# A change to a kernel

A Trainium2 kernel in raw Bass. Each change is traced through the code before it is run; then its result is given, and at the end why.

## The inputs

From the reference program:

~~~python
kernel_name = 'mk_decoder_preln_d1_seqx_r4_e0f460'
~~~

The reference program's inputs, by name, type and shape:

~~~text
x: float32 [16, 256, 512]
ctx_2048: float32 [16, 256, 512]
L0_attn_q_w: float32 [512, 512]
L0_attn_q_b: float32 [512]
L0_attn_k_w: float32 [512, 512]
L0_attn_k_b: float32 [512]
L0_attn_v_w: float32 [512, 512]
L0_attn_v_b: float32 [512]
L0_attn_o_w: float32 [512, 512]
L0_attn_o_b: float32 [512]
L0_xattn_ssm_kernel: float32 [32, 512]
L0_xattn_D: float32 [32]
L0_ffn_w_gate_up: float32 [2816, 512]
L0_ffn_w_down: float32 [512, 1408]
~~~

## The kernel

This version passes the check below. Parts that the changes do not touch are left out, as marked.

~~~python
from contextlib import ExitStack
import concourse.bass as bass
from concourse import mybir
F32 = mybir.dt.float32
F32R = mybir.dt.float32r
F16 = mybir.dt.float16
BF16 = mybir.dt.bfloat16
ALU = mybir.AluOpType
ACT = mybir.ActivationFunctionType
AX_X = mybir.AxisListType.X
P = 128
B, S, D = 16, 256, 512
TT, DT = S // P, D // P
H, HD = 16, 32
HPT = P // HD
# ... lines 16 to 18 left out
VW = HD + 1
# ... lines 20 to 28 left out
I_FF = 1408
CH = [(0, 512), (512, 512), (1024, 384)]
IT = I_FF // P
QMAX, EPS_Q = 127.0, 1e-8
FAR = 3.0e38
UP = 64.0
MAGIC = 1.5 * 2.0 ** 23
def reached(eng, sem, value):
    if not isinstance(value, int) or value > 0:
        eng.wait_ge(sem, value)
# ... lines 39 to 46 left out
ROUND = [("QK", 0, 1, 0, 1), ("QK", 1, 1, 2, 3), ("QK", 2, 1, 4, 5), ("QK", 3, 1, 6, 7), ("A", 0, -1, 8, 8), ("V", 0, 1, 8, 9),
         ("A", 1, -1, 10, 10), ("V", 1, 1, 10, 11), ("X", 0, 2, 12, 12), ("X", 1, 2, 13, 13),
         ("O", 0, -1, 13, 14), ("O", 1, -1, 14, 15)]
G = 3
JOBS0 = ([("X", m, 0, 0, 0) for m in range(TT)] + [("QK", m, 0, 0, 0) for m in range(DT)]
         + [("V", m, 0, 0, 0) for m in range(TT)] + [("X", m, 1, 0, 0) for m in range(TT)])
# ... lines 53 to 70 stand in the diff
        return size(JOBS0) + sum(size(round_jobs(k)) for k in range(i))
    return i * size(ROUND) + (count_before(LOOP0, size) - LOOP0 * size(ROUND))
# ... lines 73 to 92 stand in the diff
    def rows(self, u):
# ... lines 94 to 104 stand in the diff
    def target(self, u, b, nb):
        w, n, _ = UNITS[u]
# ... lines 107 to 117 stand in the diff
                                     apply_absolute_value=True).then_inc(self.max_done, 1)
    def find_scales(self, dve, u):
        cols = self.columns(u)
        dve.wait_ge(self.max_done, u + 1)
        self.nc.vector.tensor_scalar(self.scale[:, cols], self.maxima[:, cols], 1.0 / QMAX, EPS_Q, ALU.mult,
                                     ALU.max).then_inc(self.scale_done, 1)
        dve.wait_ge(self.scale_done, u + 1)
        self.nc.vector.reciprocal(self.inv[:, cols], self.scale[:, cols]).then_inc(self.inv_done, 1)
    def scale_rows(self, act, u):
        w, _, k = UNITS[u]
        rows, inv = self.rows(u), self.inv[:, self.columns(u)]
        act.wait_ge(self.inv_done, u + 1)
        for n in range(k):
            part = rows[:, n * D:(n + 1) * D] if w == 1 else rows
            ins = self.nc.scalar.activation(part, part, ACT.Copy, bias=MAGIC, scale=inv[:, n:n + 1])
        ins.then_inc(self.scaled, 1)
    def turn_rows(self, pe, u, b, nb, bank, eye_f):
        pe.wait_ge(self.scaled, u + 1)
        rows = self.rows(u)
        for t in range(nb):
            mm = self.nc.tensor.transpose(bank[:, t * P:(t + 1) * P], rows[:, (b + t) * P:(b + t + 1) * P], eye_f[:])
        return mm
def decoder(nc, x, ctxr, kerpad, dvec, wqT, wkT, wvT, woT, bq, bk, bv, bo, w1, w2, eye, anti, mask, out):
# ... lines 141 to 143 left out
    with ExitStack() as top:
        eye_f = top.enter_context(nc.sbuf_tensor("eye_f", [P, P], F32))
        eye_b = top.enter_context(nc.sbuf_tensor("eye_b", [P, P], BF16))
        sd = nc.dram_tensor("w_scales", (2 * N_W1 + DT, P), F32, kind="Internal").ap()
        half_neg2 = top.enter_context(nc.sbuf_tensor("half_neg2", [P, 1], F32))
        eps2 = top.enter_context(nc.sbuf_tensor("eps2", [P, 1], F32))
        wqkv = top.enter_context(nc.sbuf_tensor("wqkv", [P, 6, DT, D], F16))
        x_all = top.enter_context(nc.sbuf_tensor("x_all", [P, 4 * TT, D], F32))
        kv_0 = top.enter_context(nc.sbuf_tensor("kv0", [P, 2, 2, PM, PAIRS * HB], F16))
        w1T = wqkv[:].rearrange("p a t d -> p (a t d)").bitcast(BF16)[:, 0:DT * 2 * I_FF].rearrange("p (t d) -> p t d", t=DT)
# ... lines 154 to 160 stand in the diff
            sp.dma_start(toep, windows).then_inc(toep_loaded[p], 16)
            sp.dma_start(kv.rearrange("p g a m c -> p g (a m c)"),
                         kvd[bass.ds(h * 2, 2)].rearrange("g p c -> p g c")).then_inc(kv_loaded[p], 16)
        with ExitStack() as ctx:
            attention(nc, ctx, x, wqT, wkT, wvT, woT, bq, bk, bv, bo, w1, W, eye, mask, x1d, eye_f, eye_b, wqkv, x_all,
# ... lines 166 to 168 left out
def attention(nc, ctx, x, wqT, wkT, wvT, woT, bq, bk, bv, bo, w1, W, eye, mask, x1d, eye_f, eye_b, wqkv, x_all,
              ctxr, kerpad, dvec, kvd, tapd, half_neg2, eps2, first_conv):
    sb = lambda n, s, d: ctx.enter_context(nc.sbuf_tensor(n, s, d))
    ps = lambda n, s, d: ctx.enter_context(nc.psum_tensor(n, s, d))
    sem = lambda n: ctx.enter_context(nc.semaphore(n))
# ... lines 174 to 184 left out
    raw = [W.raw[n % 2][:] for n in range(4)]
# ... lines 186 to 222 left out
    w_split = sem("w_split")
# ... lines 224 to 236 left out
    g_full = sem("g_full")
    g_hi = sem("g_hi")
    g_free = sem("g_free")
    stacked = [sem(f"stacked{j}") for j in range(HPT)]
# ... lines 241 to 255 left out
    kv_stored = [sem(f"kv_stored{p}") for p in range(2)]
    taps_in, taps_made, taps_high, taps_low, taps_stored = (
# ... lines 258 to 266 stand in the diff
        rows = slice(HD * j, HD * j + HD)
        for r, (q, k) in enumerate(((q_hi, k_hi), (q_hi, k_lo), (q_lo, k_hi))):
            yield q_st[p][HD * r:HD * r + HD, j], q[p][rows]
            yield k_st[p][HD * r:HD * r + HD, j], k[p][rows]
    with nc.Block() as block:
        @block.sync
        def _(sp):
            def load(i):
                alone(sp, started)
                reached(sp, xn_done, i * TT)
                sp.dma_start(x_in[:], x[bass.ds(i, 1)].rearrange("a (t p) d -> p (a t) d", p=P)).then_inc(x_loaded, 16)
            def load_weights(n, w):
                reached(sp, w_split, n - 1)
                sp.dma_start(raw[n], w.rearrange("(t p) o -> p t o", p=P)).then_inc(w_in[n], 16)
            def stack(i, p, j):
# ... lines 282 to 285 left out
                for dst, src in stack_parts(p, j):
                    sp.dma_start(dst, src).then_inc(stacked[j], 16)
            def residual(i):
                sp.dma_start(x_res[:], x[bass.ds(i, 1)].rearrange("a (t p) d -> p (a t) d", p=P)).then_inc(res_loaded, 16)
            def store(i, done):
                alone(sp, started)
                sp.wait_ge(g_free, done)
# ... lines 293 to 315 left out
            sp.wait_ge(g_free, 1 + max(n for n, j in enumerate(JOBS0) if j[0] == "QK"))
            for j in range(HPT):
                stack(0, 0, j)
            def body(i, p):
                jobs = round_jobs(i)
# ... lines 321 to 330 stand in the diff
                    for half in range(2):
                        sp.wait_ge(kv_stored[half], 16)
# ... lines 333 to 339 left out
                if has(jobs, "QK"):
                    k = 1 + max(n for n, j in enumerate(jobs) if j[0] == "QK")
                    if not isinstance(i, int):
                        sp.lower_val((i + 1) * (6 * 16))
                    alone(sp, started)
# ... lines 345 to 363 stand in the diff
                    stack(i + 1, 1 - p, 3)
                store_pairs(i, 1)
# ... lines 366 to 372 stand in the diff
            sp.wait_ge(taps_low, 1)
            sp.dma_start(tapd, tap_s[:]).then_inc(taps_stored, 16)
# ... lines 375 to 379 left out
            for i in range(LOOP1, B):
                body(i, i % 2)
            store_pairs(B - 1, 2)
            store_pairs(B - 1, 3)
            store(B - 1, jobs_before(B) + len(JOBS_END))
            sp.wait_ge(taps_stored, 16)
# ... lines 386 to 393 stand in the diff
            nc.gpsimd.memset(eps2[:], EPS_LN)
            nc.gpsimd.memset(tap_f[:, TAPS - 1:TAPS], 0.0)
# ... lines 396 to 398 left out
            def norm(i):
# ... lines 400 to 402 left out
                nc.gpsimd.tensor_tensor(mean_n[:], mv[:, :, 0], minus_one[:], ALU.mult).then_inc(mean_done, 1)
# ... lines 404 to 406 left out
                nc.gpsimd.tensor_tensor(shift[:], mean_n[:], rstd[:], ALU.mult).then_inc(shift_done, 1)
            def value_bias(i, p, g):
                pool.wait_ge(att_done, i * HPT + g + 1)
# ... lines 410 to 413 left out
            def pairs(i, k):
# ... lines 415 to 419 left out
                nc.gpsimd.tensor_tensor(f[:, :, 4 * w:], c[:, :, 0:w // 2], c[:, :, w // 2:w], ALU.mult).then_inc(kv_made, 1)
            def pairs_low(i, k):
                pool.wait_ge(kv_high, i * 4 + k + 1)
                nc.gpsimd.tensor_tensor(kv_s[k % 2][:, 1], kv_f[k % 2][:], kv_s[k % 2][:, 0], ALU.subtract).then_inc(kv_low, 1)
# ... lines 424 to 428 left out
            nc.gpsimd.tensor_tensor(tap_s[:, 1], tap_f[:], tap_s[:, 0], ALU.subtract).then_inc(taps_low, 1)
            pool.wait_ge(small_in, 16 * SMALL)
            def body(i, p):
                jobs = round_jobs(i)
# ... lines 433 to 461 left out
            pool.wait_ge(res_loaded, B * 16)
# ... lines 463 to 465 left out
        def _(pe):
# ... lines 467 to 469 left out
            def split3(dst, lhs, rhs, t0=0, t1=DT):
                for t in range(t0, t1):
# ... lines 472 to 474 left out
                    mm = nc.tensor.matmul(dst, al, bh, start=False, stop=t == DT - 1)
                return mm
            def job(i, p, n, k, jobs, step, bank, x_done):
                name, m, off, s0, s1 = jobs[k]
                if step == s0:
                    reached(pe, g_free, n - G + 1)
                if name == "X":
                    pe.wait_ge(xn_done, (i + off) * TT + m + 1)
# ... lines 483 to 490 stand in the diff
                        mm = nc.tensor.transpose(bank[:, t * P:(t + 1) * P], att[1 - p][:, m, t * P:(t + 1) * P], eye_f[:])
                    mm.then_inc(g_full, 1)
                if name == "QK":
                    q = (p + off) % 2
                    if step == s0 and m == 0:
                        pe.wait_ge(g_free, x_done)
                    both = [(0, 0), (1, 1)] if s0 == s1 else [(step - s0, step - s0)]
                    for w, side in both:
                        if off == 0 and m == 0:
                            pe.wait_ge(w_split, w + 1)
                        mm = split3(bank[:, side * S:(side + 1) * S],
                                    lambda t: (w_hi[w][:, t, m * P:(m + 1) * P], w_lo[w][:, t, m * P:(m + 1) * P]),
                                    lambda t: (xT_hi[q][:, t, :], xT_lo[q][:, t, :]))
                    if step == s1:
                        mm.then_inc(g_full, 1)
                if name == "V":
                    q = (p + off) % 2
                    mm = split3(bank[:], lambda t: (xT_hi[q][:, t, m * P:(m + 1) * P], xT_lo[q][:, t, m * P:(m + 1) * P]),
                                lambda t: (w_hi[2][:, t, :], w_lo[2][:, t, :]), *share(step, s0, s1))
                    if step == s1:
                        mm.then_inc(g_full, 1)
                if name == "O":
                    if step == s0:
                        a = max(a for a, j in enumerate(jobs[:k]) if j[0] == "A" and j[1] == m)
                        pe.wait_ge(g_free, n - k + a + 1)
                    mm = split3(bank[:], lambda t: (aT_hi[:, m, t, :], aT_lo[:, m, t, :]),
                                lambda t: (w_hi[3][:, t, :], w_lo[3][:, t, :]), *share(step, s0, s1))
                    if step == s1:
                        mm.then_inc(g_full, 1)
            def scores(hn, h, p):
                reached(pe, max_done, hn - 1)
                bank, (j, t) = s_ps[h % 2], divmod(h, HPT)
                if t == 0:
                    pe.wait_ge(stacked[j], (hn // H + 1) * (6 * 16) if isinstance(hn, int) else (hn - h) * 6 + 6 * 16)
                for q0, w, at in ((0, P, 0), (P, S, P)):
                    mm = nc.tensor.matmul(bank[:, at:at + w], q_st[p][:, j, t, q0:q0 + P], k_st[p][:, j, t, 0:w],
                                          start=True, stop=True)
                mm.then_inc(s_full, 1)
            def turn(hn, h):
                pe.wait_ge(exp_done, hn + 1)
                reached(pe, plo_done, hn - 1)
                for c in range(3):
                    mm = nc.tensor.transpose(t_ps[h % 2][:, c * P:(c + 1) * P], prob[h % 2][:, c * P:(c + 1) * P], eye_f[:])
                mm.then_inc(t_full, 1)
            def values(hn, h, gn, p):
# ... lines 536 to 539 left out
                for q, tiles in ((0, ((0, 0),)), (1, ((0, 1), (1, 2)))):
                    dst = bank[:, (q * HPT + h % HPT) * VW:(q * HPT + h % HPT + 1) * VW]
                    for kt, c in tiles:
# ... lines 543 to 546 left out
                        mm = nc.tensor.matmul(dst, pl, v_hi[p][:, kt, head, 0:VW], start=False, stop=last)
                mm.then_inc(pv_done, 1)
            pe.wait_ge(eye_in, 16)
            for k, j in enumerate(JOBS0):
                if j[0] == "V" and j[1] == 0:
                    pe.wait_ge(w_split, 3)
                job(0, 0, k, k, JOBS0, 0, g_ps[k % G], TT)
            pe.wait_ge(small_done, 1)
            def body(i, p):
                jobs, n0, bank0 = round_jobs(i), jobs_before(i), first_bank(i)
                first = isinstance(i, int) and i == 0
                if isinstance(i, int) and i == 1:
                    pe.wait_ge(w_split, 4)
                for s in range(H):
# ... lines 561 to 567 left out
                    if s == 3:
                        pe.wait_ge(g_free, n0 - 2)
# ... lines 570 to 580 left out
            for s in (H, H + 1, H + 2):
# ... lines 582 to 584 left out
                values(hn - 3, s - 3, (B - 1) * HPT + (s - 3) // HPT, 1)
            n0 = jobs_before(B)
            for k in range(len(JOBS_END)):
                job(B, 0, n0 + k, k, JOBS_END, 0, g_ps[(n0 + k) % G], None)
        @block.scalar
# ... lines 590 to 596 stand in the diff
                if name == "X":
                    ins = nc.scalar.copy(xT_hi[q][:, :, m * P:(m + 1) * P], bank[:].rearrange("p (t c) -> p t c", t=DT))
                if name == "A":
                    ins = nc.scalar.copy(aT_hi[:, m], bank[:].rearrange("p (t c) -> p t c", t=DT))
                if name == "QK":
                    nc.scalar.activation(q_hi[q][:, m, :], bank[:, 0:S], ACT.Identity, bias=bq_s[:, m:m + 1])
                    ins = nc.scalar.activation(k_hi[q][:, m, :], bank[:, S:2 * S], ACT.Identity, bias=bk_s[:, m:m + 1])
# ... lines 604 to 606 left out
            def normalise(i, after):
                act.wait_ge(shift_done, i + 1)
                reached(act, g_full, after)
                for t in range(TT):
                    nc.scalar.activation(x_n[:, t, :], x_in[:, t, :], ACT.Identity, bias=shift[:, t:t + 1],
                                         scale=rstd[:, t:t + 1]).then_inc(xn_done, 1)
            def exps(hn, h):
                act.wait_ge(max_done, hn + 1)
                reached(act, t_full, hn - 1)
                for t, (at, w) in enumerate(((0, P), (P, S))):
                    ins = nc.scalar.activation(prob[h % 2][:, at:at + w], masked[h % 2][:, at:at + w], ACT.Exp,
                                               bias=negmax[:, h % 2, t:t + 1], scale=-1.0)
# ... lines 619 to 627 left out
            def weights_high(n):
                act.wait_ge(w_in[n], 16)
                nc.scalar.activation(w_hi[n][:], raw[n], ACT.Copy, scale=W_SCALE[n]).then_inc(w_hi_done, 1)
            act.dma_start(eye_f[:], eye).then_inc(eye_in, 16)
            for dst, src in SMALLS:
                act.dma_start(dst, src).then_inc(small_in, 16)
# ... lines 634 to 648 left out
            def body(i, p):
                jobs, n0, bank0 = round_jobs(i), jobs_before(i), first_bank(i)
# ... lines 651 to 675 left out
            for i in range(LOOP1, B):
                body(i, i % 2)
            for s in (H, H + 1):
                prob_high((B - 1) * H + s - 2, s - 2)
            pairs_high(B - 1, 3)
# ... lines 681 to 687 stand in the diff
            def low(i, p, n, job, bank, h):
                name, m, off, _, _ = job
                q = (p + off) % 2
                if name == "O":
                    dve.wait_ge(g_full, n + 1)
                    dve.wait_ge(res_biased, i + off + 1)
# ... lines 694 to 704 stand in the diff
                    ins = nc.vector.tensor_tensor(xT_lo[q][:, :, m * P:(m + 1) * P], bank[:].rearrange("p (t c) -> p t c", t=DT),
                                                  xT_hi[q][:, :, m * P:(m + 1) * P], ALU.subtract)
                if name == "A":
                    ins = nc.vector.tensor_tensor(aT_lo[:, m], bank[:].rearrange("p (t c) -> p t c", t=DT),
                                                  aT_hi[:, m], ALU.subtract)
                if name == "QK":
                    nc.vector.scalar_tensor_tensor(out=q_lo[q][:, m, :], in0=bank[:, 0:S], scalar=bq_s[:, m:m + 1],
# ... lines 712 to 717 left out
                ins.then_inc(g_free, 1)
# ... lines 719 to 739 left out
            def prob_low(hn, h):
                dve.wait_ge(phi_done, hn + 1)
                nc.vector.tensor_tensor(pT_lo[h % 2][:], t_ps[h % 2][:, 0:PCOL], pT_hi[h % 2][:],
                                        ALU.subtract).then_inc(plo_done, 1)
            def divide(gn, g, p):
                dve.wait_ge(pv_done, (gn + 1) * HPT)
# ... lines 746 to 754 left out
            def weights_low(n):
                dve.wait_ge(w_hi_done, n + 1)
                nc.vector.scalar_tensor_tensor(out=w_lo[n][:], in0=raw[n], scalar=W_SCALE[n], in1=w_hi[n][:],
                                               op0=ALU.mult, op1=ALU.subtract).then_inc(w_split, 1)
# ... lines 759 to 777 left out
            def body(i, p):
                jobs, n0, h0, bank0 = round_jobs(i), jobs_before(i), hi_before(i), first_bank(i)
                first = isinstance(i, int) and i == 0
                for s in range(H + 1):
# ... lines 782 to 789 left out
                    for k, j in enumerate(jobs):
                        if j[4] == s - 1:
                            low(i, p, n0 + k, j, g_ps[(bank0 + k) % G], h0 + his(jobs, k))
                    if s < H and (s >= 2 or not first):
# ... lines 794 to 803 stand in the diff
                body(i, 0)
                body(i + 1, 1)
            for i in range(LOOP1, B):
                body(i, i % 2)
            for s in (H, H + 1):
                prob_low((B - 1) * H + s - 2, s - 2)
# ... lines 810 to 823 stand in the diff
    sem = lambda n: ctx.enter_context(nc.semaphore(n))
    w1T, w2T = W.w1T, W.w2T
    s1_b = sb("s1_b", [P, 2 * I_FF], F32)
    s2_b = sb("s2_b", [P, D], F32)
    s1_row, s2_row = sb("s1_row", [2 * N_W1, P], F32), sb("s2_row", [DT, P], F32)
# ... lines 829 to 835 left out
    turned, taken = [sem(f"turned{p}") for p in range(2)], [sem(f"taken{p}") for p in range(2)]
# ... lines 837 to 846 left out
        sem(n) for n in ("xc_done", "amax_done", "vmax_done", "vrec_done", "sx_done", "xmul_done", "xt_done", "xi_done"))
# ... lines 848 to 850 left out
        sem(n) for n in ("hmax3_done", "hmax_done", "sh_done", "shr_done", "shi_done"))
# ... lines 852 to 862 left out
    def load_res(sp, h):
        alone(sp, started)
        reached(sp, x2_done, h)
        for half in range(2):
            sp.dma_start(x_r[half * 64:half * 64 + 64, :], tokens(x1d, h, half)).then_inc(res_in, 16)
# ... lines 868 to 875 stand in the diff
    qT = [sb(f"qT{p}", [P, LT, 2, WRAP * HB], F32) for p in range(2)]
    prod = [sb(f"prod{p}", [P, 2, HJ * HJ * HB], F32) for p in range(2)]
# ... lines 878 to 894 left out
    hiT = sb("hiT", [P, IT, P], BF16)
    hmax3 = sb("hmax3", [P, len(CH)], F32)
    hmax, sh = sb("hmax", [P, 1], F32), sb("sh", [P, 1], F32)
    sh_rec, sh_inv = sb("sh_rec", [P, 1], F32), sb("sh_inv", [P, 1], F32)
    x2_held = sb("x2_held", [P, D], F32)
# ... lines 900 to 915 stand in the diff
    y_ps = [ps(f"y_ps{p}", [P, 2, 512], F32) for p in range(2)]
# ... lines 917 to 922 stand in the diff
            body(r, r % 2)
        with eng.Fori(4, NH - 3, 2) as r:
# ... lines 925 to 929 left out
    with nc.Block() as block:
        @block.sync
        def _(sp):
            def body(r, p, loop=False):
                if live(r + 1, loop):
# ... lines 935 to 942 stand in the diff
                    load_scales(sp, 1)
                if live(r, loop) and not (isinstance(r, int) and r == 0):
                    load_res(sp, r)
# ... lines 946 to 954 left out
        def _(pe):
            def conv(h, p, lt, halves=(0, 1)):
# ... lines 957 to 961 left out
                for half in halves:
                    dst = y_ps[lt % 2][:, half, 0:PAIRS * HB]
                    for mt in range(lt + 1):
# ... lines 965 to 968 left out
                        mm = nc.tensor.matmul(dst, toep[p][:, 1, taps], c[:, 0, m], start=False, stop=mt == lt)
                if halves[-1] == 1:
                    mm.then_inc(y_full, 1)
            def queries(h):
                pe.wait_ge(xq_done, h + 1)
                reached(pe, x2_done, h - 1)
                reached(pe, down_done, h - 3)
                for t in range(LT):
                    mm = nc.tensor.transpose(a_ps[:, t * P:(t + 1) * P], x_q[:, t * P:(t + 1) * P], eye_f[:])
                mm.then_inc(qt_full, 1)
            def mixed(h, p):
# ... lines 980 to 982 left out
                for t in range(LT):
                    mm = nc.tensor.transpose(a_ps[:, t * P:(t + 1) * P], yT[p][:, t, :], eye_f[:])
                mm.then_inc(yt_full, 1)
            def hidden_turned(h, part):
# ... lines 987 to 991 left out
                bank, t0, n = TURN[part]
                for k in range(n):
                    mm = nc.tensor.transpose(bank[:, k * P:(k + 1) * P], hid_i[:, (t0 + k) * P:(t0 + k + 1) * P], eye_b[:])
                mm.then_inc(hi_full, 1)
            def tokens_turned(h):
                pe.wait_ge(xi_done, h + 1)
                reached(pe, hiT_done, h * 2 - 2)
                for t in range(DT):
                    mm = nc.tensor.transpose(b_ps[:, t * P:(t + 1) * P], x_i[:, t * P:(t + 1) * P], eye_b[:])
                mm.then_inc(xi_full, 1)
            def gate_up(h, c, sides=(0, 1)):
                at, w = CH[c]
                if c == 0 and sides[0] == 0:
                    pe.wait_ge(xiT_done, h + 1)
                for side, free in ((side, (gate_done, up_done)[side]) for side in sides):
# ... lines 1007 to 1009 left out
                    for t in range(DT):
                        mm = nc.tensor.matmul(f_ps[side][:, 0:w], xiT[:, t, :], w1T[:, t, side * I_FF + at:side * I_FF + at + w],
                                              start=t == 0, stop=t == DT - 1)
                    mm.then_inc(f_full, 1)
            def project_down(h, part):
                pe.wait_ge(hiT_done, h * 2 + part + 1)
                t0, n = TURN[part][1:]
                if part == 0:
                    pe.wait_ge(x2_done, min(h + 3, NH) if isinstance(h, int) else h + 3)
                    reached(pe, down_done, h)
                for t in range(t0, t0 + n):
# ... lines 1021 to 1047 stand in the diff
                if ffn_live:
                    gate_up(r - 2, 0, (0,))
                if conv_live:
                    conv(r, p, 1)
                weights(r, 2)
# ... lines 1053 to 1083 left out
        def _(act):
            def normalise(h, p):
                act.wait_ge(shift2_done, h + 1)
                reached(act, qt_full, h)
                nc.scalar.activation(x_q[:], x_ln[p][:], ACT.Identity, bias=shift2[:, 0:1], scale=rstd2[:, 0:1]).then_inc(xq_done, 1)
            def center(h, p):
                act.wait_ge(mv3_done, h + 1)
                nc.scalar.activation(x_c[:], x2[p][:], ACT.Identity, bias=mv3[:, 0:1], scale=-1.0).then_inc(xc_done, 1)
            def round_tokens(h):
                act.wait_ge(xmul_done, h + 1)
                nc.scalar.activation(x_t[:], x_c[:], ACT.Copy, bias=MAGIC, scale=x_mul[:, 0:1]).then_inc(xt_done, 1)
                act.wait_ge(xt_done, h + 1)
                reached(act, xi_full, h)
                nc.scalar.activation(x_i[:], x_t[:], ACT.Copy, bias=-MAGIC).then_inc(xi_done, 1)
            def round_hidden(h):
                def scaled(c):
                    at, w = CH[c]
                    if c == 0:
                        act.wait_ge(shi_done, h + 1)
                    nc.scalar.activation(hid_t[:, at:at + w], hid[:, at:at + w], ACT.Copy, bias=MAGIC,
                                         scale=sh_inv[:, 0:1]).then_inc(ht_done, 1)
                def whole(c):
                    at, w = CH[c]
                    act.wait_ge(ht_done, h * 3 + c + 1)
                    reached(act, hi_full, h * 2 - 1 if c == 2 else h * 2)
                    nc.scalar.activation(hid_i[:, at:at + w], hid_t[:, at:at + w], ACT.Copy, bias=-MAGIC).then_inc(hi_done, 1)
# ... lines 1110 to 1115 left out
            def hidden_out(h, part):
                act.wait_ge(hi_full, h * 2 + part + 1)
                reached(act, d_full, h)
                bank, t0, n = TURN[part]
                nc.scalar.copy(hiT[:, t0:t0 + n, :], bank[:, 0:n * P].rearrange("p (t c) -> p t c", t=n)).then_inc(hiT_done, 1)
# ... lines 1121 to 1131 left out
                nc.scalar.copy(xiT[:], b_ps[:, 0:D].rearrange("p (t c) -> p t c", t=DT)).then_inc(xiT_done, 1)
            def silus(h, p, c):
                at, w = CH[c]
# ... lines 1135 to 1155 stand in the diff
                nc.scalar.copy(x2_held[:], x2[p][:]).then_inc(hold_done, 1)
            def body(r, p, loop=False):
# ... lines 1158 to 1187 left out
        def _(pool):
# ... lines 1189 to 1205 left out
            def outs(h):
# ... lines 1207 to 1209 left out
                nc.gpsimd.tensor_tensor(y_out[:], down[:], x2_held[:], ALU.add).then_inc(out_done, 1)
            def hiddens(h, c):
# ... lines 1212 to 1215 left out
                nc.gpsimd.tensor_tensor(hid[:, at:at + w], silu[:, at:at + w], up[:, at:at + w], ALU.mult).then_inc(hid_done, 1)
            def first_norm(h):
# ... lines 1218 to 1223 left out
                nc.gpsimd.tensor_scalar(shift2[:], mv2[:, 0:1], rstd2[:, 0:1], -1.0, ALU.mult, ALU.mult).then_inc(shift2_done, 1)
# ... lines 1225 to 1248 left out
        def _(dve):
# ... lines 1250 to 1261 left out
            def products(h, p, lt):
# ... lines 1263 to 1280 left out
                nc.vector.tensor_tensor(o[:, :, 60 * HB:], y5, q[:, :, 0:w // 2], ALU.mult).then_inc(prod_done, 1)
# ... lines 1282 to 1286 left out
            def hidden_scale(h, p):
# ... lines 1288 to 1290 left out
                nc.vector.tensor_scalar(sh[:], hmax[:], sx[p][:, 0:1], QMAX * EPS_Q, ALU.mult, ALU.max).then_inc(sh_done, 1)
# ... lines 1292 to 1294 left out
                nc.vector.tensor_scalar(sh_inv[:], sx[p][:], sh_rec[:, 0:1], QMAX, ALU.mult, ALU.mult).then_inc(shi_done, 1)
# ... lines 1296 to 1303 left out
            def token_most(h):
                dve.wait_ge(amax_done, h + 1)
                dve.wait_ge(rstd3_done, h + 1)
                nc.vector.tensor_scalar(vmax[:], amax[:], rstd3[:, 0:1], QMAX * EPS_Q, ALU.mult, ALU.max).then_inc(vmax_done, 1)
            def token_scale(h, p):
                dve.wait_ge(vmax_done, h + 1)
                nc.vector.reciprocal(v_rec[:], vmax[:]).then_inc(vrec_done, 1)
                nc.vector.tensor_scalar(sx[p][:], vmax[:], 1.0 / QMAX, None, ALU.mult).then_inc(sx_done, 1)
                dve.wait_ge(vrec_done, h + 1)
                nc.vector.tensor_scalar(x_mul[:], rstd3[:], v_rec[:, 0:1], -QMAX, ALU.mult, ALU.mult).then_inc(xmul_done, 1)
            def down_scaled(h):
                dve.wait_ge(d_full, h + 1)
                reached(dve, out_done, h)
                nc.vector.scalar_tensor_tensor(out=down[:], in0=a_ps[:], scalar=sh[:, 0:1], in1=s2_b[:],
                                               op0=ALU.mult, op1=ALU.mult).then_inc(down_done, 1)
            def gates_scaled(h, c):
                at, w = CH[c]
                dve.wait_ge(f_full, h * 6 + 2 * c + 1)
                reached(dve, silu_done, h * 3 + c - 2)
                nc.vector.tensor_tensor(gate[:, at:at + w], f_ps[0][:, 0:w], s1_b[:, at:at + w], ALU.mult).then_inc(gate_done, 1)
            def ups_scaled(h, c):
                at, w = CH[c]
                dve.wait_ge(f_full, h * 6 + 2 * c + 2)
# ... lines 1327 to 1353 stand in the diff
                    dve.wait_ge(scales_in, 32)
                if conv_live:
                    products(r, p, 0)
                weights(r, 1)
# ... lines 1358 to 1409 left out
    T = lambda w: np.ascontiguousarray(w.T)
# ... lines 1411 to 1433 left out
~~~

## The check

Each version is built for the chip and then run in the instruction-level simulator with its race detector on. The run must end, and the outputs must be finite and agree with the reference within bounds. A version can fail by a data race, a semaphore race, a deadlock, NaN or inf, wrong values, a read of memory that it has not written, or a refusal by the build. The simulator fills memory that was never written with NaN and refuses most reads of bytes that still belong to an earlier tile.

## Change 1, to the kernel above

~~~diff
--- before.py
+++ after.py
@@ -53,18 +53,13 @@
 W_SCALE = (SCALE, 1.0, UP, UP)
 UNITS = [(1, n, 2) for n in range(0, 2 * 11, 2)] + [(2, n, 1) for n in range(DT)]
 N_W1 = 11
-EARLY = 4
-W_SLOT = (1, 2, 3, 4, 5, 6, 7, 9)
-UNIT_MAX = {(1, 7): 0, (1, 10): 1, (1, 12): 2, (1, 14): 3}
-UNIT_SCALE = {0: 0, 1: 1, 2: 2, 4: 3}
-ROUND_END = sorted(ROUND + [("W", k, B, at, at) for k, at in enumerate(W_SLOT)], key=lambda j: j[3])
-STEPS = [["T", 4], [5], [6], [7], [8], [9], [10], [11], [12], [13], ["T2", 14]]
+IN_ROUND, IN_TAIL = 5, 8
+UNIT_MAX = {2: 0, 5: 1, 8: 2, 11: 3, 14: 4}
+UNIT_SCALE = {4: 0, 7: 1, 10: 2, 13: 3, 16: 4}
 JOBS_END = [("A", 0, -1, 0, 0), ("A", 1, -1, 0, 0), ("O", 0, -1, 0, 0), ("O", 1, -1, 0, 0)]
 LOOP0, LOOP1 = 2, B - 2
 PAIRS_HIGH = (8, 12, 15, 3)
 def round_jobs(i):
-    if isinstance(i, int) and i == B - 1:
-        return [j for j in ROUND_END if j[0] == "W" or i + j[2] < B]
     return [j for j in ROUND if not isinstance(i, int) or 0 <= i + j[2] < B]
 def count_before(i, size):
     if isinstance(i, int):
@@ -73,20 +68,20 @@
 def jobs_before(i):
     return count_before(i, len)
 def hi_before(i):
-    return count_before(i, lambda jobs: sum(j[0] not in "OW" for j in jobs))
+    return count_before(i, lambda jobs: sum(j[0] != "O" for j in jobs))
 def first_bank(i):
     return jobs_before(i if isinstance(i, int) else LOOP0) % G
 def x_before(i):
     n_o = 2 if not isinstance(i, int) or i > 1 else 0
     return jobs_before(i) - n_o
 class Weights:
-    def __init__(self, nc, top, w1T, w2T):
+    def __init__(self, nc, top, w1T, w2T, x_all):
         sem = lambda n: top.enter_context(nc.semaphore(n))
-        self.nc, self.w1T, self.w2T = nc, w1T, w2T
+        self.nc, self.w1T, self.w2T, self.x_all = nc, w1T, w2T, x_all
         self.maxima, self.scale, self.inv = (
             top.enter_context(nc.sbuf_tensor(n, [P, 2 * N_W1 + DT], F32)) for n in ("w_max", "w_scale", "w_inv"))
         self.raw = [top.enter_context(nc.sbuf_tensor(f"w_raw{p}", [P, DT, D], F32)) for p in range(4)]
-        self.loaded = [sem(f"w_loaded{g}") for g in range(6 + DT)]
+        self.loaded = [sem(f"w_loaded{u}") for u in range(len(UNITS))]
         self.max_done, self.scale_done, self.inv_done, self.scaled = (
             sem(n) for n in ("w_max_done", "w_scale_done", "w_inv_done", "w_scaled"))
         self.down = []
@@ -94,11 +89,9 @@
         w, n, k = UNITS[u]
         if w == 2:
             return self.down[n]
-        buf = self.raw[(n // DT) % 4] if n < 4 * DT else self.raw[n // DT - 4]
-        return buf[:, n % DT:n % DT + k, :].rearrange("p k d -> p (k d)")
-    def group(self, u):
-        w, n, _ = UNITS[u]
-        return n // DT if w == 1 else 6 + n
+        return self.home(u).rearrange("p k d -> p (k d)")
+    def home(self, u):
+        return self.raw[u // 2][:, u % 2 * 2:u % 2 * 2 + 2, :] if u < 8 else self.x_all[:, 2 * u - 16:2 * u - 14, :]
     def columns(self, u):
         w, n, k = UNITS[u]
         return slice(n, n + k) if w == 1 else slice(2 * N_W1 + n, 2 * N_W1 + n + 1)
@@ -107,11 +100,11 @@
         if w == 1:
             return self.w1T[:, :, (n + b // DT) * P:(n + b // DT + 1) * P]
         return self.w2T[:, b:b + nb, n * P:(n + 1) * P]
-    def load(self, sp, g, w1):
-        n, k = g * DT, min(DT, 2 * N_W1 - g * DT)
-        sp.dma_start(self.raw[g % 4][:, 0:k, :], w1[n * P:(n + k) * P].rearrange("(t p) d -> p t d", p=P)).then_inc(self.loaded[g], 16)
+    def load(self, sp, u, w1):
+        n = UNITS[u][1]
+        sp.dma_start(self.home(u), w1[n * P:(n + 2) * P].rearrange("(t p) d -> p t d", p=P)).then_inc(self.loaded[u], 16)
     def find_maxima(self, dve, u):
-        dve.wait_ge(self.loaded[self.group(u)], 16)
+        dve.wait_ge(self.loaded[u], 16)
         rows = self.rows(u)
         self.nc.vector.tensor_reduce(self.maxima[:, self.columns(u)],
                                      rows.rearrange("p (k d) -> p k d", d=D) if UNITS[u][0] == 1 else rows, AX_X, ALU.max,
@@ -154,7 +147,7 @@
         w2T = x_all[:].rearrange("p a d -> p (a d)").bitcast(BF16)[:, 0:IT * D].rearrange("p (t d) -> p t d", t=IT)
         toep_0 = x_all[:, 4 * TT - 1, :].bitcast(F16).rearrange("p (a d) -> p a d", a=2)
         toep_loaded, kv_loaded = ([top.enter_context(nc.semaphore(f"{n}{p}")) for p in range(2)] for n in ("toep_loaded", "kv_loaded"))
-        W = Weights(nc, top, w1T, w2T)
+        W = Weights(nc, top, w1T, w2T, x_all)
         def load_conv(sp, h, toep, kv, p):
             taps = tapd[bass.ds(h, 1)]
             windows = bass.AP(taps.tensor, taps.offset, [[1, P], [TAPS, 2], [1, D]])
@@ -258,9 +251,7 @@
         sem(n) for n in ("taps_in", "taps_made", "taps_high", "taps_low", "taps_stored"))
     heads = lambda row, g: row.rearrange("p (t j c) -> p t j c", t=DT, j=HPT)[:, :, g]
     has = lambda jobs, name: any(j[0] == name for j in jobs)
-    his = lambda jobs, k: sum(j[0] not in "OW" for j in jobs[:k])
-    def w_job(k):
-        return jobs_before(B - 1) + 1 + next(n for n, j in enumerate(round_jobs(B - 1)) if j[:2] == ("W", k))
+    his = lambda jobs, k: sum(j[0] != "O" for j in jobs[:k])
     SMALLS = [(bq_raw[:], bq), (bk_s[:], bk), (mask_f[:, S - P:], mask), (bv_b[:], bv.broadcast_to([P, D])), (bo_b[:], bo.broadcast_to([P, D]))]
     SMALL = len(SMALLS)
     def stack_parts(p, j):
@@ -321,10 +312,6 @@
                 first, last = isinstance(i, int) and i == 0, isinstance(i, int) and i == B - 1
                 if has(jobs, "X"):
                     load(i + 2)
-                if isinstance(i, int) and i == 1:
-                    sp.wait_ge(w_split, 4)
-                    for g in range(2):
-                        W.load(sp, g, w1)
                 if isinstance(i, int) and i == B - 2:
                     sp.wait_ge(xn_done, B * TT)
                     sp.wait_ge(taps_stored, 16)
@@ -345,19 +332,23 @@
                     sp.wait_ge(g_free, jobs_before(i) + k)
                     stack(i + 1, 1 - p, 0)
                     stack(i + 1, 1 - p, 1)
+                if isinstance(i, int) and i == B - 2:
+                    sp.wait_ge(w_split, 4)
+                    W.load(sp, 0, w1)
+                    W.load(sp, 1, w1)
                 if last:
-                    for j in range(HPT):
-                        sp.wait_ge(stacked[j], B * (6 * 16))
-                    W.load(sp, 3, w1)
-                    sp.wait_ge(g_free, w_job(3))
-                    W.load(sp, 4, w1)
+                    sp.wait_ge(g_free, jobs_before(B - 1))
+                    W.load(sp, 8, w1)
+                    W.load(sp, 9, w1)
                 load_ctx(i, 3)
                 store_pairs(i, 0)
                 if has(jobs, "QK"):
                     stack(i + 1, 1 - p, 2)
                 if last:
-                    sp.wait_ge(g_free, w_job(4 + 3))
-                    W.load(sp, 5, w1)
+                    for j in range(HPT):
+                        sp.wait_ge(stacked[j], B * (6 * 16))
+                    W.load(sp, 6, w1)
+                    W.load(sp, 7, w1)
                 if not last:
                     load_ctx(i + 1, 0)
                 if has(jobs, "QK"):
@@ -366,7 +357,8 @@
                 if isinstance(i, int) and i == B - 2:
                     for j in range(HPT):
                         sp.wait_ge(stacked[j], (B - 1) * (6 * 16))
-                    W.load(sp, 2, w1)
+                    for u in (2, 3, 4, 5, 10):
+                        W.load(sp, u, w1)
                 if has(jobs, "O"):
                     store(i - 1, jobs_before(i) + len(jobs))
                 residual(i)
@@ -386,8 +378,8 @@
             for p in range(2):
                 sp.wait_ge(kv_stored[p], 16 * NQ // 2)
             sp.wait_ge(x_stored, 16 * B)
-            for g in range(6):
-                sp.wait_ge(W.loaded[g], 16)
+            for u in range(N_W1):
+                sp.wait_ge(W.loaded[u], 16)
         @block.gpsimd
         def _(pool):
             nc.gpsimd.memset(half_neg2[:], -0.5)
@@ -483,8 +475,6 @@
                     for t in range(DT):
                         mm = nc.tensor.transpose(bank[:, t * P:(t + 1) * P], x_n[:, m, t * P:(t + 1) * P], eye_f[:])
                     mm.then_inc(g_full, 1)
-                if name == "W":
-                    W.turn_rows(pe, m // 2, m % 2 * DT, DT, bank, eye_f).then_inc(g_full, 1)
                 if name == "A":
                     pe.wait_ge(attb_done, (i + off + 1) * HPT)
                     for t in range(DT):
@@ -590,7 +580,7 @@
         def _(act):
             def high(i, p, n, job, bank):
                 name, m, off, _, _ = job
-                if name in "OW":
+                if name == "O":
                     return
                 q = (p + off) % 2
                 act.wait_ge(g_full, n + 1)
@@ -681,7 +671,7 @@
             n0 = jobs_before(B)
             for k, j in enumerate(JOBS_END):
                 high(B, 0, n0 + k, j, g_ps[(n0 + k) % G])
-            for u in range(EARLY, EARLY + 4):
+            for u in range(IN_ROUND, IN_TAIL):
                 W.scale_rows(act, u)
         @block.vector
         def _(dve):
@@ -694,11 +684,6 @@
                     reached(dve, x_stored, (i + off) * 16)
                     nc.vector.scalar_tensor_tensor(out=x_out[:, m, :], in0=bank[:], scalar=1.0 / UP, in1=x_res[:, m, :],
                                                    op0=ALU.mult, op1=ALU.add).then_inc(g_free, 1)
-                    return
-                if name == "W":
-                    dve.wait_ge(g_full, n + 1)
-                    nc.vector.tensor_scalar(W.target(m // 2, m % 2 * DT, DT), bank[:].rearrange("p (t c) -> p t c", t=DT), MAGIC, None,
-                                            ALU.subtract).then_inc(g_free, 1)
                     return
                 dve.wait_ge(g_hi, h + 1)
                 if name == "X":
@@ -794,10 +779,10 @@
                         prob_low(hn - 2, (s - 2) % H)
                     if s == 8 and has(jobs, "X"):
                         row_stats(i + 2)
-                    if isinstance(i, int) and (i, s - 1) in UNIT_MAX:
-                        W.find_scales(dve, UNIT_MAX[i, s - 1])
-                    if isinstance(i, int) and (i, s) in UNIT_MAX:
-                        W.find_maxima(dve, UNIT_MAX[i, s])
+                    if isinstance(i, int) and i == B - 1 and s - 1 in UNIT_MAX:
+                        W.find_scales(dve, UNIT_MAX[s - 1])
+                    if isinstance(i, int) and i == B - 1 and s in UNIT_MAX:
+                        W.find_maxima(dve, UNIT_MAX[s])
             for i in range(LOOP0):
                 body(i, i % 2)
             with dve.Fori(LOOP0, LOOP1 - 1, 2) as i:
@@ -810,14 +795,11 @@
             divide(B * HPT - 1, HPT - 1, 1)
             n0, h0 = jobs_before(B), hi_before(B)
             for k, j in enumerate(JOBS_END):
-                if k in (0, 2):
-                    for u in (EARLY + k, EARLY + k + 1):
+                if k == 2:
+                    for u in range(IN_ROUND, IN_TAIL):
                         W.find_maxima(dve, u)
                         W.find_scales(dve, u)
                 low(B, 0, n0 + k, j, g_ps[(n0 + k) % G], h0 + his(JOBS_END, k))
-            for u in range(EARLY + 4, N_W1):
-                W.find_maxima(dve, u)
-                W.find_scales(dve, u)
 def mixer(nc, ctx, x1d, sd, w2, W, out, eye_f, eye_b, half_neg2, eps2, toep_0, kv_0, toep_loaded, kv_loaded, load_conv_of):
     sb = lambda n, s, d: ctx.enter_context(nc.sbuf_tensor(n, s, d))
     ps = lambda n, s, d: ctx.enter_context(nc.psum_tensor(n, s, d))
@@ -868,8 +850,11 @@
     def first_loads(sp):
         sp.sem_inc(started, 1)
         load_prep(sp, 0, 0)
+        load_down(sp, 0)
         load_prep(sp, 1, 1)
-        load_res(sp, 0)
+        load_down(sp, 1)
+        load_down(sp, 2)
+        load_down(sp, 3)
     st2, mv2, var2, rstd2 = sb("st2", [P, 6], F32), sb("mv2", [P, 2], F32), sb("var2", [P, 1], F32), sb("rstd2", [P, 1], F32)
     shift2 = sb("shift2", [P, 1], F32)
     x_q = sb("x_q", [P, D], F32)
@@ -900,16 +885,21 @@
     down = sb("down", [P, D], F32)
     y_out = sb("y_out", [P, D], F32)
     W.down = [t[:] for t in (gate, silu, up, hid)]
-    PARTS = [(0, DT, 0), (DT, DT, 1)], [(0, 4, 0), (4, 4, 1), (8, IT - 8, 0)]
-    ORDER = [(step, item, b, nb, side) for step, items in enumerate(STEPS) for item in items
-             for b, nb, side in ([(0, 0, 0)] if isinstance(item, str) else PARTS[UNITS[item][0] - 1])]
-    NUMBERED = [(step, item, b, nb, side, sum(o[4] == side for o in ORDER[:k])) for k, (step, item, b, nb, side) in enumerate(ORDER)]
-    TAKEN = [sum(o[4] == side for o in ORDER) for side in range(2)]
+    HALVES = [(u, b, DT) for u in range(N_W1) for b in (0, DT)]
+    DOWNS = [(u, b, nb) for u in range(N_W1, len(UNITS)) for b, nb in ((0, 4), (4, 4), (8, IT - 8))]
+    FIRST = HALVES[:9] + ["T"] + HALVES[9:15]
+    FIRST_ACT = (0, 1, 3, 5, 7, 10, 12, 14)
+    LATER = HALVES[15:] + DOWNS + ["T2"]
+    SETS = [(0, item, k % 6, int(k in FIRST_ACT)) for k, item in enumerate(FIRST)]
+    SETS += [(1 + k // 2, item, k % 2, k % 2) for k, item in enumerate(LATER)]
+    place = lambda k: sum(o[3] == SETS[k][3] for o in SETS[:k])
+    DOWN_MAX, DOWN_SCALE = {2: 0, 4: 1, 5: 2, 7: 3}, {3: 0, 5: 1, 6: 2, 8: 3}
     def load_down(sp, n):
-        sp.dma_start(W.down[n], w2[n * P:(n + 1) * P, :]).then_inc(W.loaded[6 + n], 16)
+        sp.dma_start(W.down[n], w2[n * P:(n + 1) * P, :]).then_inc(W.loaded[N_W1 + n], 16)
     def load_scales(sp, part):
         rows, n0, n1, out = ((s1_row, 0, 2 * N_W1, s1_b), (s2_row, 2 * N_W1, 2 * N_W1 + DT, s2_b))[part]
-        sp.wait_ge(taken[0], 1 + next(o[5] for o in NUMBERED if o[1] == ("T", "T2")[part]))
+        k = next(k for k, o in enumerate(SETS) if o[1] == ("T", "T2")[part])
+        sp.wait_ge(taken[SETS[k][3]], 1 + place(k))
         sp.dma_start(sd[n0:n1], rows[:]).then_inc(scales_out, 16)
         sp.wait_ge(scales_out, 16 * (part + 1))
         sp.dma_start(out[:], sd[n0:n1].rearrange("n p -> (n p)").unsqueeze(0).broadcast_to([P, (n1 - n0) * P])).then_inc(scales_in, 16)
@@ -917,6 +907,7 @@
     f_ps = [ps(f"f_ps{p}", [P, 512], F32) for p in range(2)]
     a_ps = ps("a_ps", [P, 512], F32)
     b_ps = ps("b_ps", [P, 1024], BF16)
+    BANKS = [f_ps[0][:], f_ps[1][:], y_ps[0][:, 0], y_ps[0][:, 1], y_ps[1][:, 0], y_ps[1][:, 1]]
     TURN = [(f_ps[1][:].bitcast(BF16), 8, IT - 8), (b_ps[:], 0, 8)]
     def rounds(eng, body):
         for r in range(4):
@@ -935,8 +926,7 @@
                     load_conv(sp, r + 1, 1 - p)
                 if isinstance(r, int) and r == 0:
                     load_scales(sp, 0)
-                    for n in range(DT):
-                        load_down(sp, n)
+                    load_res(sp, 0)
                 if live(r + 2, loop):
                     load_prep(sp, r + 2, p)
                 if isinstance(r, int) and r == 1:
@@ -1021,27 +1011,38 @@
                     mm = nc.tensor.matmul(a_ps[:], hiT[:, t, :], w2T[:, t, :], start=t == TURN[0][1], stop=t == 7)
                 if part == 1:
                     mm.then_inc(d_full, 1)
+            def bank_free(k):
+                for n in range(k - 1, -1, -1):
+                    if SETS[n][2] == SETS[k][2]:
+                        pe.wait_ge(taken[SETS[n][3]], place(n) + 1)
+                        return
+            def turn_set(k):
+                _, item, bank, side = SETS[k]
+                bank_free(k)
+                if isinstance(item, str):
+                    src, rows = ((W.scale[:, 0:2 * N_W1], 2 * N_W1), (W.scale[:, 2 * N_W1:], DT))[item == "T2"]
+                    pe.wait_ge(W.scale_done, N_W1 if item == "T" else len(UNITS))
+                    mm = nc.tensor.transpose(BANKS[bank][0:rows, 0:P], src, eye_f[:])
+                else:
+                    mm = W.turn_rows(pe, *item, BANKS[bank], eye_f)
+                mm.then_inc(turned[side], 1)
             def weights(r, k):
                 if not isinstance(r, int) or r > 1:
                     return
-                for step, item, b, nb, side, n in NUMBERED:
-                    if step != 5 * r + k:
-                        continue
-                    reached(pe, taken[side], n)
-                    if isinstance(item, str):
-                        src, rows = ((W.scale[:, 0:2 * N_W1], 2 * N_W1), (W.scale[:, 2 * N_W1:], DT))[item == "T2"]
-                        pe.wait_ge(W.scale_done, N_W1 if item == "T" else len(UNITS))
-                        mm = nc.tensor.transpose(f_ps[0][0:rows, 0:P], src, eye_f[:])
-                    else:
-                        mm = W.turn_rows(pe, item, b, nb, f_ps[side], eye_f)
-                    mm.then_inc(turned[side], 1)
-            weights(0, 0)
-            queries(0)
+                for n, o in enumerate(SETS):
+                    if o[0] == 5 * r + k:
+                        turn_set(n)
+            for k in range(len(FIRST)):
+                turn_set(k)
+                if k == 10:
+                    queries(0)
+            for side in range(2):
+                pe.wait_ge(taken[side], 1 + max(place(k) for k in range(len(FIRST)) if SETS[k][2] > 1 and SETS[k][3] == side))
             def body(r, p, loop=False):
                 conv_live, ffn_live, down_live = live(r, loop), live(r - 2, loop), live(r - 3, loop)
                 if isinstance(r, int) and r == 2:
                     for side in range(2):
-                        pe.wait_ge(taken[side], TAKEN[side])
+                        pe.wait_ge(taken[side], sum(o[3] == side for o in SETS))
                 if conv_live:
                     conv(r, p, 0)
                 weights(r, 1)
@@ -1135,21 +1136,38 @@
                 act.wait_ge(gate_done, h * 3 + c + 1)
                 reached(act, hid_done, h * 3 + c - 2)
                 nc.scalar.activation(silu[:, at:at + w], gate[:, at:at + w], ACT.Silu, scale=sx[p][:, 0:1]).then_inc(silu_done, 1)
+            def take(k):
+                _, item, bank, side = SETS[k]
+                if side == 0:
+                    return
+                act.wait_ge(turned[1], place(k) + 1)
+                if item == "T2":
+                    nc.scalar.activation(s2_row[:], BANKS[bank][0:DT, 0:P], ACT.Copy, scale=1.0 / QMAX).then_inc(taken[1], 1)
+                    return
+                nb = item[2]
+                nc.scalar.activation(W.target(*item), BANKS[bank][:, 0:nb * P].rearrange("p (t c) -> p t c", t=nb), ACT.Copy,
+                                     bias=-MAGIC).then_inc(taken[1], 1)
             def weights(r, k):
-                if not isinstance(r, int) or r > 1 or (r, k) == (1, 0):
+                if not isinstance(r, int) or r > 1:
                     return
-                step = 5 * r + k
-                for item in STEPS[step + 1] if step + 1 < len(STEPS) else []:
-                    if not isinstance(item, str) and item >= EARLY + 4:
-                        W.scale_rows(act, item)
-                for s, item, b, nb, side, n in NUMBERED:
-                    if s == step and side == 1:
-                        act.wait_ge(turned[1], n + 1)
-                        nc.scalar.activation(W.target(item, b, nb), f_ps[1][:, 0:nb * P].rearrange("p (t c) -> p t c", t=nb), ACT.Copy,
-                                             bias=-MAGIC).then_inc(taken[1], 1)
-            weights(0, 0)
+                for n, o in enumerate(SETS):
+                    if o[0] == 5 * r + k:
+                        take(n)
+                if 5 * r + k in DOWN_SCALE:
+                    W.scale_rows(act, N_W1 + DOWN_SCALE[5 * r + k])
+            take(0)
+            W.scale_rows(act, 8)
+            take(1)
+            W.scale_rows(act, 9)
+            take(3)
+            W.scale_rows(act, 10)
+            take(5)
             normalise(0, 0)
+            take(7)
+            take(10)
             queries_out(0, 0)
+            take(12)
+            take(14)
             def hold(h, p):
                 reached(act, out_done, h)
                 act.wait_ge(x2_done, h + 1)
@@ -1327,27 +1345,33 @@
                 reached(dve, hid_done, h * 3 + c - 2)
                 nc.vector.tensor_tensor(up[:, at:at + w], f_ps[1][:, 0:w], s1_b[:, I_FF + at:I_FF + at + w],
                                         ALU.mult).then_inc(up_done, 1)
+            def take(k):
+                _, item, bank, side = SETS[k]
+                if side == 1:
+                    return
+                dve.wait_ge(turned[0], place(k) + 1)
+                if item == "T":
+                    nc.vector.tensor_copy(s1_row[:], BANKS[bank][0:2 * N_W1, 0:P]).then_inc(taken[0], 1)
+                    return
+                nb = item[2]
+                nc.vector.tensor_scalar(W.target(*item), BANKS[bank][:, 0:nb * P].rearrange("p (t c) -> p t c", t=nb), MAGIC, None,
+                                        ALU.subtract).then_inc(taken[0], 1)
             def weights(r, k):
-                if not isinstance(r, int) or r > 1 or (r, k) == (1, 0):
+                if not isinstance(r, int) or r > 1:
                     return
-                step = 5 * r + k
-                for item in STEPS[step + 2] if step + 2 < len(STEPS) else []:
-                    if not isinstance(item, str) and item >= N_W1:
-                        W.find_maxima(dve, item)
-                        W.find_scales(dve, item)
-                for s, item, b, nb, side, n in NUMBERED:
-                    if s == step and side == 0:
-                        dve.wait_ge(turned[0], n + 1)
-                        if item == "T":
-                            nc.vector.tensor_copy(s1_row[:], f_ps[0][0:2 * N_W1, 0:P]).then_inc(taken[0], 1)
-                        elif item == "T2":
-                            nc.vector.tensor_scalar(s2_row[:], f_ps[0][0:DT, 0:P], 1.0 / QMAX, None, ALU.mult).then_inc(taken[0], 1)
-                        else:
-                            nc.vector.tensor_scalar(W.target(item, b, nb), f_ps[0][:, 0:nb * P].rearrange("p (t c) -> p t c", t=nb),
-                                                    MAGIC, None, ALU.subtract).then_inc(taken[0], 1)
+                for n, o in enumerate(SETS):
+                    if o[0] == 5 * r + k:
+                        take(n)
+                if 5 * r + k in DOWN_MAX:
+                    W.find_maxima(dve, N_W1 + DOWN_MAX[5 * r + k])
+                    W.find_scales(dve, N_W1 + DOWN_MAX[5 * r + k])
+            for u in range(IN_TAIL, N_W1):
+                W.find_maxima(dve, u)
+                W.find_scales(dve, u)
             ln_stats(0, 0)
             aggregate(0, st2, st2_done, mv2, mv2_done)
-            weights(0, 0)
+            for k in range(len(FIRST)):
+                take(k)
             def body(r, p, loop=False):
                 conv_live, ffn_live = live(r, loop), live(r - 2, loop)
                 if isinstance(r, int) and r == 2:
~~~

### Trace

1. Hunks in order.
- Constants: the "W" jobs and `ROUND_END` go; `UNIT_MAX`/`UNIT_SCALE` hold steps of round B-1.
- `hi_before` loses its "W" filter.
- `Weights`: `loaded` goes from 10 to 15 semaphores; `home(u)` puts units 0-7 in `raw`, 8-10 in `x_all`.
- `load`, `find_maxima`: one DMA and one semaphore per unit.
- SP loop: loads move to rounds 14 and 15; the final waits cover 11 units.
- PE, Activation, Vector: the "W" branches go.
- Attention tail: Activation scales 5-7; Vector measures them before k=2.
- Mixer: `first_loads` takes `load_down`; `load_res(0)` follows `load_scales(0)`.
- `SETS`/`BANKS`: six PSUM banks, then two; new `turn_set`, `take`, `bank_free`.

2. Loads. Units 0,1 come in round 14, unit 8,9 in round 15, then 6,7, and 2,3,4,5,10 at the end of round 14. All of 0..10 appear once, so `for u in range(N_W1): sp.wait_ge(W.loaded[u], 16)` can finish. Each has its own semaphore with one increment of 16, so no two DMAs share a count.

3. `raw` homes. `self.raw[u // 2][:, u % 2 * 2:u % 2 * 2 + 2, :]`: unit 7 gives raw[3], rows 2:4, in bounds. raw[0] and raw[1] held the attention weights (`W.raw[n % 2]`); `sp.wait_ge(w_split, 4)` precedes, and it counts the last reader, `weights_low`. raw[2] is loaded behind `stacked >= (B - 1) * 96` and raw[3] behind `B * 96`, as the older groups 2 and 3 were. What else may lie in raw[2:4] is in left-out lines; the guards moved together with the buffers.

4. `x_all` homes. Units 8, 9, 10 take rows 0-1, 2-3, 4-5 of eight; `toep_0` is row 7 and is not touched. Which attention tensors lie in rows 0-5 is left out. The guards: 8 and 9 wait `g_free >= jobs_before(B - 1)`, which covers every X, QK and V job (X ends in round 13, QK and V in round 14). Unit 10 follows in round 14 a wait of `jobs_before(i) + k`, which covers the X jobs of round 13. These guards would suit x, its normalised copy and its transposes. They would not suit `x_res` or `x_out`, which O jobs still use in round 15. The printed lines do not place either in these rows, so no fault is shown.

5. Does `w2T` overwrite unit rows too soon? `w2T` is 11*512 bf16 = 11264 bytes, rows 0 to 5.5, so it overlaps units 8-10. LATER begins with HALVES[15:], seven entries (7b, 8a, 8b, 9a, 9b, 10a, 10b), then the downs. The first down part (11, 0, 4) writes tiles 0-3, bytes 0-4096, which is unit 8's rows; it is taken after its own transpose, behind 8a and 8b on PE. Part (11, 4, 4) writes unit 9's rows, index 8, behind 9a and 9b at 3 and 4. Part (11, 8, 3) writes unit 10's, index 9, behind 5 and 6. The Trainium skill's TensorE page states that MATMULs start and complete in program order, so `turned[side]` from the later transpose covers the earlier reads.

6. Scales in the round. Vector: maxima at s=2,5,8,11,14 for units 0-4, `find_scales` one step later, at 15 for the last. Its loop `for s in range(H + 1)` reaches 16. Activation uses `UNIT_SCALE` with key 16; its loop lies in lines 651-675, left out. If it stopped at 15, unit 4 would never be scaled and PE would hang on `scaled`. Vector's loop has the extra step, but Activation's bound cannot be seen. This remains a risk without a printed fault.

7. Order of counters. Vector does units 0-4, 5-7 (k == 2), 8-10, then 11-14 at steps 2,4,5,7. Activation scales 0-4, 5-7, 8, 9, 10, then 11-14 at steps 3,5,6,8. Both ascend, so the waits `u + 1` name the right unit. Vector's wait for loads 6 and 7 depends on SP passing `stacked >= B * 96`, issued earlier, and no cycle arises.

8. First sets. Sixteen sets, bank k % 6, T at k=9 (bank 3, Vector). Activation takes 0,1,3,5,7,10,12,14; Vector 2,4,6,8,9,11,13,15. PE set 6 waits for set 0, 7 for 1, 8 for 2, 9 for 3, 10 for 4; then `queries(0)` waits for `xq_done`. Activation reaches `normalise` after take(5), set 5 being before it on PE. Its `shift2_done` comes through `aggregate`, which Vector issues before any take. Set 9 waits `scale_done >= 11`, reached by the loop over 8-10 at Vector's start. Set 10 needs only Vector's take(4). `queries_out` needs `qt_full`, after set 10. Sets 11-15 wait for 5, 6, 7, 8, 9, all taken without waiting on them. No cycle.

9. Banks. A full set is 512 fp32, exactly one bank; T writes [22, 128] there. Before `conv` writes `y_ps`, PE waits on the highest place in banks 2-5: set 15 gives taken[0] >= 8, set 14 gives taken[1] >= 8. LATER uses f_ps only, which `gate_up` first writes at r=2, after both sides total 18. `bank_free` finds the nearest prior user and waits for its taker, so PE never writes a bank under a read.

10. Later steps. Twenty entries: index 18 and 19 (T2) fall on step 10 = 5*1+5. The older `STEPS` also had eleven entries, so `weights(1, 5)` must have been called. Down 11 turns from step 4, scaled at 3; 12 from 6, scaled at 5; 13 from 7, scaled at 6; 14 from 9, scaled at 8. Each scale precedes its turn.

11. The exclusion `(r, k) == (1, 0)` is dropped. Would a call with k=0 repeat step 5? The older code had no such exclusion on PE, and a `weights(r, 0)` in a body would have repeated step 0 at r=0 beside the explicit call. The printed bodies begin with `weights(r, 1)`. No such call is shown.

12. Scales out. T2 now goes to Activation (index 19, odd): `s2_row` is [4, 128], and a ScalarE PSUM read with a scale is legal. `load_scales` waits on `taken[SETS[k][3]]`, the matching side. Part 0 waits for Vector's T, issued before any body, so `load_res(0)` behind it is not held by a cycle visible here. At r=1, `load_res(1)` sits behind T2 as before; where Activation's `weights(1, 5)` stands is left out.

13. `load_down` into gate, silu, up and hid: apart from `scale_rows`, which scales them in place, their first other writes are at r=2, after unit 14 is turned and taken. `W.down` is set before `first_loads` is called.

14. Nothing printed fails. The riskiest new access is the `w2T` write over units 8-10 in `x_all`, closed by the order of LATER and `act.wait_ge(turned[1], place(k) + 1)` with its Vector twin. The remaining doubt is in hidden lines: the Activation loop's bound, the tenants of `x_all`, and Activation's place for T2. The forecast is a pass, with a hang the likeliest alternative.

Verdict before the run: it passes the check (chance of passing: 73 in 100).

### Result

The version passed the check.

## Why change 1 passed

A near version deadlocked:

~~~text
DeadlockException: Deadlock detected!
simulate(): machine quiescent with 8 timeline(s) still parked — deadlock:
  The program has branches, so an instruction said to be still to come may never run.
  Core 0: SP is stuck at I-6487 (DMACopy, kernel.py:903): taken0 (Sem179) is 18 and must be >= 19. Everything found on this core that adds to it has run; DVE I-9278 (TensorScalarPtr, kernel.py:1356) is the last in program order.
  Core 0: PE is stuck at I-7051 (EventSemaphore, just before kernel.py:957): taken0 (Sem179) is 18 and must be >= 19. Everything found on this core that adds to it has run; DVE I-9278 (TensorScalarPtr, kernel.py:1356) is the last in program order.
[cut]
~~~

From that version to this one:

~~~diff
--- before.py
+++ after.py
@@ -888,11 +888,11 @@
     HALVES = [(u, b, DT) for u in range(N_W1) for b in (0, DT)]
     DOWNS = [(u, b, nb) for u in range(N_W1, len(UNITS)) for b, nb in ((0, 4), (4, 4), (8, IT - 8))]
-    FIRST = HALVES[:9] + ["T"] + HALVES[9:14]
-    FIRST_ACT = (0, 1, 3, 5, 7, 10, 12)
-    LATER = HALVES[14:] + DOWNS + ["T2"]
+    FIRST = HALVES[:9] + ["T"] + HALVES[9:15]
+    FIRST_ACT = (0, 1, 3, 5, 7, 10, 12, 14)
+    LATER = HALVES[15:] + DOWNS + ["T2"]
     SETS = [(0, item, k % 6, int(k in FIRST_ACT)) for k, item in enumerate(FIRST)]
     SETS += [(1 + k // 2, item, k % 2, k % 2) for k, item in enumerate(LATER)]
     place = lambda k: sum(o[3] == SETS[k][3] for o in SETS[:k])
-    DOWN_MAX, DOWN_SCALE = {2: 0, 4: 1, 5: 2, 7: 3}, {4: 0, 5: 1, 6: 2, 8: 3}
+    DOWN_MAX, DOWN_SCALE = {2: 0, 4: 1, 5: 2, 7: 3}, {3: 0, 5: 1, 6: 2, 8: 3}
     def load_down(sp, n):
         sp.dma_start(W.down[n], w2[n * P:(n + 1) * P, :]).then_inc(W.loaded[N_W1 + n], 16)
@@ -1168,4 +1168,5 @@
             queries_out(0, 0)
             take(12)
+            take(14)
             def hold(h, p):
                 reached(act, out_done, h)
~~~

The fragile place is the count of later sets. `SETS += [(1 + k // 2, item, k % 2, k % 2) ...]` gives each entry of `LATER` a step, and `weights` returns on `r > 1`. The largest k of its calls is in left-out lines; the message bears out that it is 5, so that no step above 10 = 5 * 1 + 5 is ever issued. Here `HALVES[15:]` leaves 7 halves; with 12 down parts and "T2" that is 20 entries. "T2" has index 19, step 10, and is issued.

The near version keeps `HALVES[14:]`: 8 + 12 + 1 = 21 entries. "T2" has index 20, step 11, which would need r = 2. It is never turned or taken. It is even, so on side 0, after 8 first sets and 10 later ones: place 18. `load_scales(sp, 1)` waits for `taken[0]` at 1 + 18 = 19, and PE's `sum(o[3] == side for o in SETS)` is also 19. The message shows exactly this: taken0 is 18, must be >= 19, with every increment run, and both SP and PE parked. The rule comes from the code: a wait counted over all of `SETS` needs every step to be reachable.

Moving one more half into `FIRST` cures it. The new sixteenth set, index 15, is taken by Vector's loop over `FIRST`, and index 14 passes from Vector to Activation, which empties it with `take(14)`. The earlier `DOWN_SCALE` entry (3 for unit 11) follows from that shift, because the first down part now turns at step 4.

The trace in hindsight. The forecast was right. Step 10 decided it: 20 entries, "index 18 and 19 (T2) fall on step 10", and the old eleven-entry `STEPS` show that step 10 is issued. Recounted, its steps for the four down units hold, as do the totals of 18 per side in step 9. Step 14 ranked the `w2T` overlap as the riskiest access; the near run shows that the step limit was a closer edge. Steps 3, 4, 6, 11 and 12 rested partly on left-out lines: tenants of `raw` and `x_all`, Activation's loop bound, the `weights` calls. The pass settles these for the simulator; nothing was run on a chip.

To carry over. When work is spread over numbered steps of a software pipeline and a later wait counts the whole list, compute the last item's step and compare it with the last step that the calls and their early return can reach.
